# A change to a kernel

A Trainium2 kernel in Tile for eight cores. Each change is traced through the code before it is run; then its result is given, and at the end why.

## The inputs

From the reference program:

~~~python
kernel_name = 'mk_seq_preln_d2_jaxref_r8_714adf'
~~~

The reference program's inputs, by name, type and shape, before any split over the cores:

~~~text
L0_attn_x: bfloat16 [8, 512, 128]
L0_attn_w_in: bfloat16 [128, 128]
L0_attn_log_lambda: bfloat16 [128]
L0_attn_w_out: bfloat16 [128, 128]
L0_attn_D_skip: bfloat16 [128]
L0_attn_ln1_g: bfloat16 [128]
L0_attn_ln1_b: bfloat16 [128]
L0_attn_ln2_g: bfloat16 [128]
L0_attn_ln2_b: bfloat16 [128]
L0_attn_w1: bfloat16 [256, 128]
L0_attn_b1: bfloat16 [256]
L0_attn_w2: bfloat16 [128, 256]
L0_attn_b2: bfloat16 [128]
L0_ffn_router_w: bfloat16 [8, 128]
L0_ffn_w1: bfloat16 [8, 256, 128]
L0_ffn_w2: bfloat16 [8, 128, 256]
L1_attn_Wq: bfloat16 [128, 128]
L1_attn_Wk: bfloat16 [128, 128]
L1_attn_Wv: bfloat16 [128, 128]
L1_attn_Wo: bfloat16 [128, 128]
L1_ffn_gate_w: bfloat16 [128, 8]
L1_ffn_bias: bfloat16 [8]
L1_ffn_up_w: bfloat16 [8, 128, 512]
L1_ffn_up_b: bfloat16 [8, 512]
L1_ffn_down_w: bfloat16 [8, 512, 128]
L1_ffn_down_b: bfloat16 [8, 128]
L1_ffn_sw_up: bfloat16 [128, 512]
L1_ffn_sb_up: bfloat16 [512]
L1_ffn_sw_down: bfloat16 [512, 128]
L1_ffn_sb_down: bfloat16 [128]
~~~

## The kernel

This version passes the check below. Parts that the changes do not touch are left out, as marked.

~~~python
import concourse.bass as bass
from concourse import mybir
from concourse.replica_groups import get_cc_xor_peer_info
F32 = mybir.dt.float32
BF = mybir.dt.bfloat16
I32 = mybir.dt.int32
U32 = mybir.dt.uint32
AF = mybir.ActivationFunctionType
OP = mybir.AluOpType
AX = mybir.AxisListType
PSUM = bass.MemoryType.PSUM
EPS = 1e-5
LNEXP = "natural_log_exp_and_others"
GELU = "gelu_and_others"
def input_shard_spec():
    return {"L0_attn_x": (("core_a", "core_b", "hbm"), None, None)}
def kernel(tc, ins, outs):
    body(tc, ins, outs)
def body(tc, ins, outs):
    nc = tc.nc
    out = outs[0]
    ENG = mybir.EngineType
    md = tc.manual_schedule(engines={ENG.Activation, ENG.SP, ENG.PE, ENG.DVE})
    md.__enter__()
    mc = tc.manual_schedule(engines={ENG.Pool})
    mc.__enter__()
    T = 512
    NT = 4
    with (
        tc.tile_pool(name="const", bufs=1) as cp,
        tc.tile_pool(name="act", bufs=1) as ap,
        tc.tile_pool(name="work", bufs=2) as wp,
    ):
        x_nat = cp.tile([128, NT, 128], BF, name="x_nat")
        wa = cp.tile([128, 6, 128], BF, name="wa")
        fw1T = cp.tile([128, 1, 2048], BF, name="fw1T")
        fw2T = cp.tile([128, 2, 1024], BF, name="fw2T")
        upw = cp.tile([128, 9, 512], BF, name="upw")
        dww = cp.tile([128, 9, 4, 128], BF, name="dww")
        nc.sync.dma_start(x_nat[:], ins["L0_attn_x"][:].rearrange("b (n p) d -> p (b n) d", p=128))
        nc.scalar.dma_start(wa[:, 0, :], ins["L0_attn_w_in"][:])
        nc.sync.dma_start(wa[:, 1, :], ins["L0_attn_w_out"][:])
        nc.sync.dma_start(wa[:, 2:4, :], ins["L0_attn_w1"][:].rearrange("(c p) d -> p c d", p=128))
        nc.sync.dma_start(wa[:, 4:6, :], ins["L0_attn_w2"][:].rearrange("p (c d) -> p c d", c=2))
        wq4 = cp.tile([128, 4, 128], BF, name="wq4")
        for i, nme in enumerate(["L1_attn_Wq", "L1_attn_Wk", "L1_attn_Wv", "L1_attn_Wo"]):
            nc.sync.dma_start(wq4[:, i, :], ins[nme][:])
        nc.sync.dma_start_transpose(fw1T[:], ins["L0_ffn_w1"][:].rearrange("e f d -> (e f) d"))
        nc.sync.dma_start_transpose(fw2T[:], ins["L0_ffn_w2"][:].rearrange("e h f -> (e h) f"))
        nc.sync.dma_start(upw[:, 8, :], ins["L1_ffn_sw_up"][:])
        ubc = cp.tile([128, 9, 512], BF, name="ubc")
        nc.sync.dma_start(ubc[:, 8, :], ins["L1_ffn_sw_up"][:][0:1, :].to_broadcast([128, 512]))
        nc.sync.dma_start(ubc[:, 0:8, :], ins["L1_ffn_up_w"][:][:, 0:1, :].rearrange("e h i -> h e i").to_broadcast([128, 8, 512]))
        nc.sync.dma_start(dww[:, 8, :, :], ins["L1_ffn_sw_down"][:].rearrange("(c p) h -> p c h", p=128))
        nc.sync.dma_start(upw[:, 0:8, :], ins["L1_ffn_up_w"][:].rearrange("e h i -> h e i"))
        nc.sync.dma_start(dww[:, 0:8, :, :].rearrange("p e c h -> p (e c) h"), ins["L1_ffn_down_w"][:].rearrange("e (c p) h -> p (e c) h", p=128))
        vca = cp.tile([128, 4], BF, name="vca")
        vcb = cp.tile([128, 4], BF, name="vcb")
        def col(eng, tl, i, nme, w=1):
            eng.dma_start(tl[:, i:i + w], ins[nme][:].rearrange("(w d) -> d w", w=w), allow_slow_non_contiguous=True)
        col(nc.scalar, vca, 0, "L0_attn_ln1_g")
        col(nc.scalar, vca, 1, "L0_attn_ln1_b")
        nc.scalar.preload_act_table_set(LNEXP)
        eps1 = cp.tile([128, 1], F32, name="eps1")
        nc.vector.memset(eps1[:], EPS)
        eps2 = cp.tile([128, 1], F32, name="eps2")
        nc.vector.memset(eps2[:], EPS * EPS / (1 + EPS))
        pri = cp.tile([1, 8], F32, name="pri")
        for e in range(8):
            nc.vector.memset(pri[:, e:e + 1], e / 16)
        wz = cp.tile([128, 128], BF, name="wz")
        nc.vector.memset(wz[:], 0.0)
        ident = cp.tile([128, 128], BF, name="ident")
        nc.gpsimd.memset(ident[:], 0.0)
        nc.gpsimd.affine_select(ident[:], ident[:], [[-1, 128]], OP.not_equal, 1.0, base=0, channel_multiplier=1)
        col(nc.gpsimd, vca, 2, "L0_attn_log_lambda")
        col(nc.gpsimd, vca, 3, "L0_attn_D_skip")
        col(nc.gpsimd, vcb, 0, "L0_attn_ln2_g")
        col(nc.gpsimd, vcb, 1, "L0_attn_ln2_b")
        lmn = cp.tile([128, 2], F32, name="lmn")
        nc.gpsimd.tensor_scalar(lmn[:, 0:1], vca[:, 2:3], 0.0, None, OP.min)
        nc.gpsimd.tensor_scalar(lmn[:, 1:2], vca[:, 2:3], -1.0, 0.0, OP.mult, OP.min)
        col(nc.gpsimd, vcb, 2, "L0_attn_b1", 2)
        b2r = cp.tile([1, 128], BF, name="b2r")
        nc.gpsimd.dma_start(b2r[:], ins["L0_attn_b2"][:].rearrange("(o d) -> o d", o=1))
        ones = cp.tile([1, 128], BF, name="ones")
        nc.vector.memset(ones[:], 1.0)
        vrow = cp.tile([8, 128], BF, name="vrow")
        nc.gpsimd.dma_start(vrow[:], ins["L0_ffn_router_w"][:])
        gw = cp.tile([128, 8], BF, name="gw")
        nc.gpsimd.dma_start(gw[:], ins["L1_ffn_gate_w"][:])
        gwb = cp.tile([128, 8], BF, name="gwb")
        nc.gpsimd.dma_start(gwb[:], ins["L1_ffn_gate_w"][:][0:1, :].to_broadcast([128, 8]))
        gbias = cp.tile([1, 8], BF, name="gbias")
        nc.gpsimd.dma_start(gbias[:], ins["L1_ffn_bias"][:].rearrange("(o d) -> o d", o=1))
        dbias = cp.tile([9, 128], BF, name="dbias")
        nc.gpsimd.dma_start(dbias[0:8, :], ins["L1_ffn_down_b"][:])
        nc.gpsimd.dma_start(dbias[8:9, :], ins["L1_ffn_sb_down"][:].rearrange("(o d) -> o d", o=1))
        cmask = cp.tile([128, 128], BF, name="cmask")
        nc.gpsimd.memset(cmask[:], 0.0)
        nc.gpsimd.affine_select(cmask[:], cmask[:], [[-1, 128]], OP.is_ge, -1e30, base=0, channel_multiplier=1)
        VA = ap.tile([128, NT, 16, 9], BF, name="VA")
        nc.gpsimd.memset(VA[:], 1.0)
        gm = cp.tile([128, 4], BF, name="gm")
        nc.gpsimd.memset(gm[:], 0.0)
        for g in range(4):
            nc.gpsimd.memset(gm[32 * g:32 * g + 32, g:g + 1], 1.0)
        nhalf = cp.tile([128, 1], F32, name="nhalf")
        nc.gpsimd.memset(nhalf[:], -0.5)
        vc = cp.tile([128, 8], F32, name="vc")
        g1, b1l, lgl, Dsk, g2 = (vc[:, i:i + 1] for i in range(5))
        def stats(srcs, nme):
            n = len(srcs)
            st = wp.tile([128, n, 6], F32, name="st_" + nme)
            mv = wp.tile([128, n, 2], F32, name="mv_" + nme)
            for i, s in enumerate(srcs):
                nc.vector.bn_stats(st[:, i, :], s)
                nc.vector.bn_aggr(mv[:, i, :], st[:, i, :])
            return mv
        def rstd(mv, n, nme, eps=None):
            r = wp.tile([128, n], F32, name="r_" + nme)
            nc.scalar.activation(r[:], mv[:, :, 1], AF.Ln, bias=(eps or eps1)[:])
            nc.scalar.activation(r[:], r[:], AF.Exp, scale=-0.5)
            return r
        def norm(dst, src, mv, r, i, eng=None):
            (eng or nc.vector).tensor_scalar(dst, src, mv[:, i, 0:1], r[:, i:i + 1], OP.subtract, OP.mult)
        rwT = cp.tile([128, 8], BF, name="rwT")
        wqT = cp.tile([128, 4, 128], BF, name="wqT")
        wkm = cp.tile([128, 4, 128], BF, name="wkm")
        nc.gpsimd.memset(wkm[:], 0.0)
        z1T = ap.tile([128, T], BF, name="z1T")
        acc = ap.tile([128, NT, 128], F32, name="acc")
        waT = cp.tile([128, 6, 128], BF, name="waT")
        with tc.tile_pool(name="psA", bufs=1, space=PSUM) as pa:
            def pt(shape=None, dt=F32):
                return pa.tile(shape or [128, 512], dt, name="pa", tag="pa", bufs=4)
            wt2 = pa.tile([128, 1024], BF, name="wt2")
            wmt = pa.tile([128, 512], F32, name="wm")
            def fl(n):
                for _ in range(n):
                    nc.tensor.matmul(wmt[:, 0:128], wz[:], wz[:], start=True, stop=True, skip_group_check=True)
            H = (0, 1)
            zr = ap.tile([128, NT, 128], BF, name="zr")
            z0 = ap.tile([128, NT, 128], BF, name="z0")
            st0 = wp.tile([128, NT, 6], F32, name="st0")
            mv0 = wp.tile([128, NT, 2], F32, name="mv0")
            r2 = wp.tile([128, NT], F32, name="r2")
            r1 = wp.tile([128, NT], F32, name="r1")
            g1p = cp.tile([128, 1], F32, name="g1p")
            dgD = cp.tile([128, 128], BF, name="dgD")
            nmr = cp.tile([128, NT], F32, name="nmr")
            lsum = cp.tile([128, 1], F32, name="lsum")
            lam2 = cp.tile([128, 2], F32, name="lam2")
            woT = cp.tile([128, 128], BF, name="woT")
            w1g = cp.tile([128, 2, 128], BF, name="w1g")
            b1p = cp.tile([128, 2], F32, name="b1p")
            fl(24)
            wt1 = pt([128, 1024], BF)
            nc.tensor.transpose(wt1[:, 0:128], wa[:, 0, :], ident[:])
            nc.tensor.transpose(wt1[:, 128:256], wa[:, 1, :], ident[:])
            for h in H:
                for t in (2 * h, 2 * h + 1):
# ... lines 163 to 165 left out
                hs = slice(2 * h, 2 * h + 2)
                nc.scalar.activation(r2[:, hs], mv0[:, hs, 1], AF.Ln, bias=eps2[:])
                if h == 0:
                    nc.scalar.activation(lmn[:], lmn[:], AF.Exp)
                nc.scalar.activation(r2[:, hs], r2[:, hs], AF.Exp, scale=-0.5)
            nc.scalar.activation(r1[:], mv0[:, :, 1], AF.Ln, bias=eps1[:])
            nc.scalar.activation(r1[:], r1[:], AF.Exp, scale=-0.5)
            nc.vector.tensor_copy(vc[:, 0:4], vca[:])
            nc.vector.tensor_scalar(g1p[:], vca[:, 0:1], float((1 + EPS) ** -0.5), None, OP.mult)
            nc.vector.tensor_add(lsum[:], lmn[:, 0:1], lmn[:, 1:2])
            zps = []
            fl(6)
            for i in range(2):
                nc.tensor.transpose(wt2[:, i * 128:(i + 1) * 128], wa[:, 2 + i, :], ident[:])
            fl(2)
            for h in H:
                zp = pt([128, 1024], BF)
                for i in range(2):
# ... lines 184 to 187 left out
                    if t == 1:
                        nc.vector.tensor_scalar(lam2[:], lmn[:], lsum[:], None, OP.mult)
                    nc.tensor.transpose(zp[:, i * 128:(i + 1) * 128], zr[:, t, :], ident[:])
                    fl(1)
                zps.append(zp)
            nc.vector.tensor_copy(waT[:, 0, :], wt1[:, 0:128])
            nc.vector.scalar_tensor_tensor(nmr[:], mv0[:, :, 0], -1.0, r1[:], OP.mult, OP.mult)
            nc.vector.tensor_scalar(woT[:], wt1[:, 128:256], lam2[:, 1:2], None, OP.mult)
            nc.vector.tensor_scalar(dgD[:], ident[:], Dsk, None, OP.mult)
            us = []
            for h in H:
                u = ap.tile([128, 256], BF, name="u%d" % h)
                nc.scalar.activation(u[:], zps[h][:, 0:256], AF.Identity, bias=b1l, scale=g1p[:])
                us.append(u)
            hps = [pa.tile([128, 4, 128], F32, name="hp", tag="hp", bufs=2) for _ in H]
            ys = []
            prev = 0.0
            for h in H:
                up = pt()
                nc.tensor.matmul(up[:, 0:256], waT[:, 0, :], us[h][:], start=True, stop=True)
                y = ap.tile([128, 256], BF, name="ys%d" % h)
                nc.vector.tensor_tensor_scan(y[:], lam2[:, 0:1].to_broadcast([128, 256]), up[:, 0:256], prev, OP.mult, OP.add)
                prev = y[:, 255:256]
                ys.append(y)
                if h == 0:
                    fl(2)
                    for i in range(2, 4):
                        nc.tensor.transpose(wt2[:, i * 128:(i + 1) * 128], wa[:, 2 + i, :], ident[:])
            for t in range(NT):
                nc.scalar.activation(z0[:, t, :], x_nat[:, t, :], AF.Identity, bias=nmr[:, t:t + 1], scale=r1[:, t:t + 1])
            for i in range(4):
                nc.tensor.transpose(wt2[:, (4 + i) * 128:(5 + i) * 128], wq4[:, i, :], ident[:])
            nc.scalar.copy(waT[:, 2:6, :].rearrange("p a b -> p (a b)"), wt2[:, 0:512])
            fl(4)
            mvh = [wp.tile([128, 2, 2], F32, name="mvh%d" % h) for h in H]
            sth = [wp.tile([128, 2, 6], F32, name="sth%d" % h) for h in H]
            rh = [wp.tile([128, 2], F32, name="rh%d" % h) for h in H]
            for h in H:
                hp = hps[h]
                for i in range(2):
                    sl = slice(i * 128, (i + 1) * 128)
                    nc.tensor.matmul(hp[:, i, :], us[h][:, sl], dgD[:], start=i == 0, stop=False, skip_group_check=True)
                nc.tensor.matmul(hp[:, 0:2, :], ident[:], z0[:, 2 * h:2 * h + 2, :], start=False, stop=False, skip_group_check=True)
                if h == 0:
                    fl(2)
                for i in range(2):
                    sl = slice(i * 128, (i + 1) * 128)
                    nc.tensor.matmul(hp[:, i, :], ys[h][:, sl], woT[:], start=False, stop=True, skip_group_check=True)
                for i in range(2):
                    nc.vector.bn_stats(sth[h][:, i, :], hp[:, i, :])
                for i in range(2):
                    nc.vector.bn_aggr(mvh[h][:, i, :], sth[h][:, i, :])
                nc.scalar.activation(rh[h][:], mvh[h][:, :, 1], AF.Ln, bias=eps1[:])
                nc.scalar.activation(rh[h][:], rh[h][:], AF.Exp, scale=-0.5)
            psb = pt()
            for c in range(2):
                nc.tensor.matmul(psb[:, c:c + 1], waT[:, 2 + c, :], vcb[:, 1:2], start=True, stop=True)
            rps = pt([128, 1024], BF)
            nc.tensor.transpose(rps[:, 0:8], vrow[:], ident[0:8, 0:8])
            nc.scalar.copy(wqT[:].rearrange("p a b -> p (a b)"), wt2[:, 512:1024])
            nc.scalar.copy(rwT[:], rps[:, 0:8])
            nc.vector.tensor_copy(vc[:, 4:8], vcb[:])
            nc.vector.tensor_scalar(w1g[:], waT[:, 2:4, :], g2, None, OP.mult)
            for j in range(4):
                nc.gpsimd.tensor_copy(wkm[:, j, :].rearrange("p (g j d) -> p g j d", g=4, j=4)[:, :, j, :],
# ... lines 253 to 256 left out
            for h in H:
                h2 = ap.tile([128, 2, 128], BF, name="h2%d" % h)
                hq = pt([128, 1024], BF)
                for i in range(2):
                    norm(h2[:, i, :], hps[h][:, i, :], mvh[h], rh[h], i)
                    nc.tensor.transpose(hq[:, i * 128:(i + 1) * 128], h2[:, i, :], ident[:])
                    fl(2)
                nc.tensor.matmul(hps[h][:, 0:2, :], ident[:], x_nat[:, 2 * h:2 * h + 2, :], start=False, stop=False, skip_group_check=True)
                nc.tensor.matmul(hps[h][:, 0:2, :], ones[:], b2r[:].unsqueeze(1).to_broadcast([1, 2, 128]), start=False, stop=False, skip_group_check=True)
                h2T = ap.tile([128, 256], BF, name="h2T%d" % h)
# ... lines 267 to 269 left out
            for h in H:
                hid = [ap.tile([128, 256], BF, name="hid%d%d" % (h, c)) for c in range(2)]
# ... lines 272 to 281 left out
            for h in H:
# ... lines 283 to 285 left out
                stz = wp.tile([128, 2, 6], F32, name="stz%d" % h)
                mv = wp.tile([128, 2, 2], F32, name="mvz%d" % h)
# ... lines 288 to 296 left out
            for h in H:
                z1 = ap.tile([128, 2, 128], BF, name="z1%d" % h)
# ... lines 299 to 310 left out
        def stats_mv(h, nme):
            return (wp.tile([128, 2, 6], F32, name="st_%s%d" % (nme, h)), wp.tile([128, 2, 2], F32, name="mv_%s%d" % (nme, h)))
        with tc.tile_pool(name="psB", bufs=1, space=PSUM, reuse_waits="tile") as pb:
            def p2():
                return pb.tile([128, 2, 512], F32, name="p2", tag="p2", bufs=3)
            def p1(dt=F32):
                return pb.tile([128, 512] if dt == F32 else [128, 1024], dt, name="p1", tag="p1", bufs=2)
            hps, yps = [], {}
            def b_up(e):
                hp = p2()
                for h in range(2) if e == 0 else ():
                    for c in range(2):
                        nc.tensor.matmul(hp[:, c, h * 256:(h + 1) * 256], fw1T[:, 0, c * 128:(c + 1) * 128], z1T[:, h * 256:(h + 1) * 256],
                                         start=True, stop=True)
                for c in range(2) if e else ():
                    nc.tensor.matmul(hp[:, c, :], fw1T[:, 0, e * 256 + c * 128:e * 256 + (c + 1) * 128], z1T[:], start=True, stop=True)
                hps.append(hp)
            def b_down(e):
                ha = wp.tile([128, 2, T], BF, name="ha", bufs=3)
                nc.scalar.activation(ha[:], hps[e][:], AF.Gelu)
                yp = p1()
                for t in range(NT):
                    for c in range(2):
                        nc.tensor.matmul(yp[:, t * 128:(t + 1) * 128], ha[:, c, t * 128:(t + 1) * 128],
                                         fw2T[:, c, e * 128:(e + 1) * 128], start=c == 0, stop=c == 1)
                yps[e] = yp
            def b_add(e, ts):
                for t in ts:
                    nc.vector.scalar_tensor_tensor(acc[:, t, :], yps[e][:, t * 128:(t + 1) * 128], gate[:, t, e:e + 1], acc[:, t, :], OP.mult, OP.add)
# ... lines 340 to 343 left out
            lg = ap.tile([128, NT, 8], F32, name="lg")
            nc.vector.tensor_copy(lg[:].rearrange("p a b -> p (a b)"), lgp[:, 0:32])
            b_up(1)
            mx = ap.tile([128, NT, 8], F32, name="mx")
            for t in range(NT):
                nc.vector.max(mx[:, t, :], lg[:, t, :])
            m12 = ap.tile([128, NT], F32, name="m12")
            nc.vector.tensor_add(m12[:], mx[:, :, 0], mx[:, :, 1])
            mk = ap.tile([128, NT, 8], F32, name="mk")
            nc.vector.tensor_tensor(mk[:], lg[:], mx[:, :, 1:2].to_broadcast([128, NT, 8]), OP.is_ge)
            dl = ap.tile([128, NT, 8], F32, name="dl")
            nc.vector.scalar_tensor_tensor(dl[:], m12[:].unsqueeze(2).to_broadcast([128, NT, 8]), -0.5, lg[:], OP.mult, OP.add)
            tg = ap.tile([128, NT, 8], F32, name="tg")
            gate = ap.tile([128, NT, 8], F32, name="gate")
# ... lines 358 to 368 left out
            def statc(h):
                st, mv = stats_mv(h, "c")
                for i in range(2):
                    nc.vector.bn_stats(st[:, i, :], acc[:, 2 * h + i, :])
                for i in range(2):
                    nc.vector.bn_aggr(mv[:, i, :], st[:, i, :])
                mvs.append(mv)
            wb = p2()
            for _ in range(8):
                nc.tensor.matmul(wb[:, 0, :], ident[:], z1T[:], start=True, stop=True, skip_group_check=True)
            b_add(6, (0, 1))
            b_add(7, (0, 1))
# ... lines 381 to 383 left out
            z2n = [ap.tile([128, 128], BF, name="z2n%d" % t) for t in range(NT)]
# ... lines 385 to 388 left out
        x3 = ap.tile([128, NT, 128], F32, name="x3")
        z3h = [ap.tile([128, 256], BF, name="z3h%d" % h) for h in range(2)]
        evd = [nc.dram_tensor("evd%d" % h, [7, 2, 128, 128], BF) for h in range(2)]
        zts = [ap.tile([128, 128], BF, name="zts%d" % t) for t in range(NT)]
        for t in range(NT):
            nc.gpsimd.memset(zts[t][:, 0:1], 1.0)
        gwd = cp.tile([128, 8], F32, name="gwd")
        gwh = cp.tile([128, 8], BF, name="gwh")
        gwl = cp.tile([128, 8], BF, name="gwl")
# ... lines 398 to 406 left out
        with tc.tile_pool(name="psM", bufs=1, space=PSUM, reuse_waits="tile") as pmm:
            def pm(dt=F32):
                return pmm.tile([128, 512] if dt == F32 else [128, 1024], dt, name="pm", tag="pm", bufs=1)
            def po():
                return pmm.tile([128, 512], F32, name="po", tag="po", bufs=1)
            psS = tc.tile_pool(name="psS", bufs=1, space=PSUM, reuse_waits="tile")
            pc = psS.__enter__()
            def psu():
                return pc.tile([128, 2, 512], F32, name="psu", tag="psu", bufs=3)
            AC, VC = nc.scalar.copy, nc.vector.tensor_copy
            z2h = [ap.tile([128, 256], BF, name="z2h%d" % h) for h in range(2)]
            QT = [ap.tile([128, 256], BF, name="QT%d" % h) for h in range(2)]
            KT = ap.tile([128, 4, T], BF, name="KT")
            def z2T(h, eng):
                zp = pm(BF)
                for i in range(2):
                    nc.tensor.transpose(zp[:, i * 128:(i + 1) * 128], z2n[2 * h + i][:], ident[:])
                eng(z2h[h][:], zp[:, 0:256])
            def q_mm(h, dst):
                nc.tensor.matmul(dst, wqT[:, 0, :], z2h[h][:], start=True, stop=True)
            def k_mm(h, a, dst):
                for i in range(2):
                    nc.tensor.matmul(dst[:, i * 256:(i + 1) * 256], wkm[:, 2 * a + i, :], z2h[h][:], start=True, stop=True)
            def v_mm(h, dst):
                for i in range(2):
                    nc.tensor.matmul(dst[:, i * 128:(i + 1) * 128], z2h[h][:, i * 128:(i + 1) * 128], wqT[:, 2, :], start=True, stop=True)
            def q_cp(h, src):
                nc.vector.tensor_scalar(QT[h][:], src, float(8 ** -0.5), None, OP.mult)
            def k_cp(h, a, src, eng):
                eng(KT[:, 2 * a:2 * a + 2, h * 256:(h + 1) * 256], src.rearrange("p (i w) -> p i w", i=2))
            def v_cp(h, src, eng):
                eng(VA[:, 2 * h:2 * h + 2, :, 0:8], src.rearrange("p (t h d) -> p t h d", t=2, h=16))
            QM = {t: ap.tile([128, 4, 128], BF, name="QM%d" % t) for t in range(NT)}
            def q_mask(t):
                nc.gpsimd.tensor_tensor(QM[t][:], QT[t // 2][:, (t % 2) * 128:(t % 2 + 1) * 128].unsqueeze(1).to_broadcast([128, 4, 128]),
                                        gm[:].unsqueeze(2).to_broadcast([128, 4, 128]), OP.mult)
            z2T(0, AC)
            ka, kb, k1, s0 = pm(), psu(), psu(), psu()[:, 0, :]
            qp = po()
            for _ in range(3):
                nc.tensor.matmul(s0, ident[:], z1T[:], start=True, stop=True, skip_group_check=True)
            q_mm(0, qp[:, 0:256])
            nc.tensor.matmul(ka[:, 0:256], wkm[:, 0, :], z2h[0][:], start=True, stop=True)
            nc.tensor.matmul(kb[:, 0, 0:256], wkm[:, 1, :], z2h[0][:], start=True, stop=True)
            k_mm(0, 1, k1[:, 0, :])
            q_cp(0, qp[:, 0:256])
            nc.scalar.copy(KT[:, 0, 0:256], ka[:, 0:256])
            nc.vector.tensor_copy(KT[:, 1, 0:256], kb[:, 0, 0:256])
            vp = po()
            v_mm(0, vp[:, 0:256])
            nc.tensor.matmul(s0, ident[:], z1T[:], start=True, stop=True, skip_group_check=True)
            s1 = psu()[:, 0, :]
            q_mask(1)
            rs.append(rstd(mvs[1], 2, "c1"))
            k_cp(0, 1, k1[:, 0, :], AC)
            v_cp(0, vp[:, 0:256], AC)
            for t in (2, 3):
                norm(z2n[t][:], acc[:, t, :], mvs[1], rs[1], t - 2)
            pts = {}
            sk = [0]
            hooks = {}
            tl = {}
            def units(qt):
                W = (qt + 1) * 128
                hpb = 512 // W
                nb = 4 // hpb
                nm = wp.tile([128, 16], F32, name="nm")
                nm0 = wp.tile([128, 16], F32, name="nm0", bufs=1)
                P = wp.tile([128, 16, W], BF, name="P%d" % qt, bufs=1)
                PT = wp.tile([128, 16 * (qt + 1), 128], BF, name="PT%d" % qt, bufs=1)
                pts[qt] = PT
                for b in range(nb):
                    n4 = 4 * hpb
                    for a in range(2):
                        if qt == 2:
                            for g in range(2):
                                gg = 2 * a + g
                                p = b * 4 + gg
                                sv = ps1()[:, 0:W]
                                nc.tensor.matmul(sv, QM[qt][:, gg, :], KT[:, b, 0:W], start=True, stop=False, skip_group_check=True)
                                nc.tensor.matmul(sv[:, W - 128:W], ident[:], cmask[:], start=False, stop=True, skip_group_check=True)
                                nc.vector.tensor_reduce(nm[:, p:p + 1], sv, AX.X, OP.max, negate=True)
                                nc.scalar.activation(P[:, p, :], sv, AF.Exp, bias=nm[:, p:p + 1])
                            after(qt, b, a, P, PT, n4)
                            continue
                        first = sk[0] == 0
                        if first:
                            svs = [u.rearrange("p (i w) -> p i w", w=W) for u in (s0, s1)]
                        else:
                            sv = psu()[:, :, 0:hpb * W].rearrange("p g (i w) -> p g i w", w=W)
                            svs = [sv[:, g] for g in range(2)]
                        for g in range(2):
                            gg = 2 * a + g
                            gs = slice(32 * gg, 32 * gg + 32)
                            for i in range(hpb):
                                if first:
                                    nc.tensor.matmul(svs[g][:, i, :], QT[0][gs, 128:256], KT[gs, b * hpb + i, 0:W],
                                                     start=i == 0, stop=False, skip_group_check=True, tile_position=(32 * gg, 0))
                                else:
                                    nc.tensor.matmul(svs[g][:, i, :], QM[qt][:, gg, :], KT[:, b * hpb + i, 0:W], start=i == 0, stop=False, skip_group_check=True)
                            nc.tensor.matmul(svs[g][:, :, W - 128:W], ident[:], cmask[:].unsqueeze(1).to_broadcast([128, hpb, 128]),
                                             start=False, stop=True, skip_group_check=True)
                        p0 = (b * 4 + 2 * a) * hpb
                        if not first:
                            nc.vector.tensor_reduce(nm[:, p0:p0 + 2 * hpb].rearrange("p (g i) -> p g i", g=2), sv, AX.X, OP.max, negate=True)
                        for g in range(2):
                            nmx = nm0 if first and g else nm
                            if first:
                                nc.vector.tensor_reduce(nmx[:, g * hpb:(g + 1) * hpb], svs[g], AX.X, OP.max, negate=True)
                            for i in range(hpb):
                                p = p0 + g * hpb + i
                                nc.scalar.activation(P[:, p, :], svs[g][:, i, :], AF.Exp, bias=nmx[:, p:p + 1])
                        after(qt, b, a, P, PT, n4)
            def after(qt, b, a, P, PT, n4):
                if a == 1:
                    nc.sync.dma_start_transpose(PT[:, b * n4 * (qt + 1):(b + 1) * n4 * (qt + 1), :],
                                                P[:, b * n4:(b + 1) * n4, :].rearrange("p h w -> p (h w)"))
                for hk in hooks.get(sk[0], []):
                    hk()
                sk[0] += 1
            def warm(tile_, n):
                for _ in range(n):
                    nc.tensor.matmul(tile_[:], ident[:], KT[:, 0, :], start=True, stop=True, skip_group_check=True)
            def tPV(qt, b, dst=None):
                hpb = 512 // ((qt + 1) * 128)
                PT = pts[qt]
                if b == 0:
                    tl["o", qt] = dst or po()
                o = tl["o", qt]
                for g in range(4):
                    for i in range(hpb):
                        p = (b * 4 + g) * hpb + i
                        h = 4 * g + b * hpb + i
                        for kt in range(qt + 1):
                            nc.tensor.matmul(o[:, h * 9:h * 9 + 9], PT[:, p * (qt + 1) + kt, :], VA[:, kt, h, :],
                                             start=b == 0 and g == 0 and i == 0 and kt == 0, stop=kt == qt, skip_group_check=True)
            def tN(qt):
                tNa(qt)
                tNb(qt)
            def tNa(qt):
                ov = tl["o", qt][:, 0:144].rearrange("p (h d) -> p h d", h=16)
                rc = wp.tile([128, 16], F32, name="rc")
                nc.vector.reciprocal(rc[:], ov[:, :, 8])
                tl["r", qt] = ov, rc
            def tNb(qt):
                ov, rc = tl["r", qt]
                on = wp.tile([128, 16, 8], BF, name="on")
                nc.vector.tensor_mul(on[:], ov[:, :, 0:8], rc[:].unsqueeze(2).to_broadcast([128, 16, 8]))
                tl["on", qt] = on
            def tT(qt, eng=None):
                op_ = pm(BF)
                nc.tensor.transpose(op_[:, 0:128], tl["on", qt][:].rearrange("p h d -> p (h d)"), ident[:])
                oT = wp.tile([128, 128], BF, name="oT")
                (eng or VC)(oT[:], op_[:, 0:128])
                tl["oT", qt] = oT
            def tX(qt, act=False, split=False):
                wo = pm()
                nc.tensor.matmul(wo[:, 0:128], tl["oT", qt][:], wqT[:, 3, :], start=True, stop=True)
                nc.vector.tensor_add(x3[:, qt, :], acc[:, qt, :], wo[:, 0:128])
                mv = stats([x3[:, qt, :]], "t")
                zt = zts[qt]
                if act:
                    r = rstd(mv, 1, "t")
                    tl["n", qt] = lambda: norm(zt[:, 1:128], x3[:, qt, 1:128], mv, r, 0)
                    return
                r = wp.tile([128, 1], F32, name="r_t2")
                nc.gpsimd.tensor_scalar(r[:], mv[:, 0, 1:2], EPS, None, OP.add)
                nc.gpsimd.tensor_tensor(r[:], r[:], nhalf[:], OP.pow)
                tl["n", qt] = lambda: norm(zt[:, 1:128], x3[:, qt, 1:128], mv, r, 0, None if split else nc.gpsimd)
                if not split:
                    tl["n", qt]()
            TL = [[1, 3], [0, 2]]
            WHERE = {t: (h, i) for h in range(2) for i, t in enumerate(TL[h])}
            def tZ(qt):
                h, i = WHERE[qt]
                zq = pm(BF)
                nc.tensor.transpose(zq[:, 0:128], zts[qt][:], ident[:])
                nc.vector.tensor_copy(z3h[h][:, i * 128:(i + 1) * 128], zq[:, 0:128])
            h1 = {}
            def h1b():
                h1["qv"], h1["k"] = po(), pm()
                q_mm(1, h1["qv"][:, 0:256])
                k_mm(1, 0, h1["k"][:])
                q_cp(1, h1["qv"][:, 0:256])
                q_mask(3)
                q_mask(0)
                q_mask(2)
                k_cp(1, 0, h1["k"][:], AC)
            def h1c():
                k = pm()
                k_mm(1, 1, k[:])
                k_cp(1, 1, k[:], VC)
            def h1d():
                v_mm(1, h1["qv"][:, 256:512])
                v_cp(1, h1["qv"][:, 256:512], VC)
            hooks.update({
                0: [lambda: z2T(1, VC)],
                1: [h1b],
                3: [h1c],
                4: [h1d],
                8: [lambda: tPV(1, 0)],
                9: [lambda: tPV(1, 1)],
                12: [lambda: tN(1)],
                13: [lambda: tT(1), lambda: tPV(3, 0), lambda: tPV(3, 1)],
                14: [lambda: tX(1), lambda: tPV(3, 2)],
                15: [lambda: tPV(3, 3)],
                16: [lambda: tN(3), lambda: tZ(1)],
                17: [lambda: tT(3, AC)],
                19: [lambda: tX(3, True)],
                20: [lambda: tl["n", 3](), lambda: warm(pm(), 4)],
                21: [lambda: tZ(3), lambda: tPV(2, 0), lambda: warm(pm(), 4)],
            })
            for qt in (1, 3, 0):
                units(qt)
            psS.__exit__(None, None, None)
            psS = tc.tile_pool(name="psT", bufs=1, space=PSUM, reuse_waits="tile")
            pc1 = psS.__enter__()
            def ps1():
                return pc1.tile([128, 512], F32, name="ps1", tag="ps1", bufs=6)
            units(2)
            nc.scalar.preload_act_table_set(GELU)
            psS.__exit__(None, None, None)
            psD = tc.tile_pool(name="psD", bufs=1, space=PSUM, reuse_waits="tile")
            pd = psD.__enter__()
            def d2():
                return pd.tile([128, 2, 512], F32, name="d2", tag="d2", bufs=2)
            def d1():
                return pd.tile([128, 512], F32, name="d1", tag="d1", bufs=2)
            mines = [ap.tile([128, 128], BF, name="mine%d" % t) for t in range(NT)]
            SH = 8
            st = [{}, {}]
            def route_mm(h):
                z3 = z3h[h]
                lgp = pm()
                for t in range(2):
                    nc.tensor.matmul(lgp[:, t * 8:t * 8 + 8], z3[:, t * 128:(t + 1) * 128], gwh[:], start=True, stop=False)
                    nc.tensor.matmul(lgp[:, t * 8:t * 8 + 8], z3[:, t * 128:(t + 1) * 128], gwl[:], start=False, stop=True)
                sc = wp.tile([128, 2, 8], F32, name="sc")
                nc.scalar.activation(sc[:].rearrange("p a b -> p (a b)"), lgp[:, 0:16], AF.Tanh, scale=0.5)
                w9 = wp.tile([128, 2, 9], BF, name="w9")
                nc.gpsimd.memset(w9[:, :, 8:9], 1.0)
                st[h].update(sc=sc, w9=w9, acc2=wp.tile([128, 2, 128], F32, name="acc2"))
            def route_mask(h):
                sc = st[h]["sc"]
                nc.vector.tensor_scalar(sc[:], sc[:], 0.5, 0.5, OP.mult, OP.add)
                yield
                mx2 = wp.tile([128, 2, 8], F32, name="mx2")
                for t in range(2):
                    nc.vector.max(mx2[:, t, :], sc[:, t, :])
                yield
                mk2 = wp.tile([128, 2, 8], BF, name="mk2")
                nc.vector.tensor_tensor(mk2[:], sc[:], mx2[:, :, 1:2].to_broadcast([128, 2, 8]), OP.is_ge)
                st[h].update(mx2=mx2, mk2=mk2)
                yield
            def key_mm(h, kp):
                for t in range(2):
                    nc.tensor.matmul(kp[0:1, 0:8], st[h]["w9"][:, 0, 8:9], st[h]["mk2"][:, t, :], start=t == 0, stop=t == 1)
                st[h]["kp"] = kp
            def route_idx(h):
                key = wp.tile([1, 8], F32, name="key")
                nc.vector.scalar_tensor_tensor(key[:], st[h]["kp"][0:1, 0:8], 0.0, pri[:], OP.is_gt, OP.add)
                yield
                srt = wp.tile([1, 8], F32, name="srt")
                nc.vector.max(srt[:], key[:])
                yield
                idx = wp.tile([1, 16], U32, name="idx")
                nc.vector.max_index(idx[:, 8:16], srt[:], key[:])
                nc.vector.tensor_scalar(idx[:, 0:8].bitcast(I32), srt[:], 1.0, None, OP.is_lt)
                st[h]["idx"] = idx
                yield
            def route_w(h):
                sc, mx2, w9 = st[h]["sc"], st[h]["mx2"], st[h]["w9"]
                den = wp.tile([128, 2, 1], F32, name="den")
# ... lines 680 to 683 left out
                scd = wp.tile([128, 2, 8], F32, name="scd")
                nc.vector.tensor_mul(scd[:], sc[:], den[:].to_broadcast([128, 2, 8]))
                yield
                w2g = wp.tile([128, 2, 8], F32, name="w2g")
# ... lines 688 to 692 left out
            def routerT(h):
                wtb = pm(BF)
                for t in range(2):
                    nc.tensor.transpose(wtb[0:9, t * 128:(t + 1) * 128], st[h]["w9"][:, t, :], ident[:])
                wT = wp.tile([9, 256], BF, name="wT")
                st[h]["wT"] = wT
                nc.vector.tensor_copy(wT[:], wtb[0:9, 0:256])
            def d_bias(h):
                bp = po()
                for t in range(2):
                    nc.tensor.matmul(bp[:, t * 128:(t + 1) * 128], st[h]["wT"][:, t * 128:(t + 1) * 128], dbias[:],
                                     start=t == 0, stop=True, skip_group_check=True)
                acc2 = st[h]["acc2"][:].rearrange("p a b -> p (a b)")
                nc.vector.tensor_add(acc2, acc2, bp[:, 0:256])
            gens = []
            def step(n=1):
                for _ in range(n):
                    while gens:
                        try:
                            next(gens[0])
                            break
                        except StopIteration:
                            gens.pop(0)
            def load(h):
                _, v = nc.values_load_multi_w_load_instructions(
                    st[h]["idx"][0:1, 4:12].bitcast(I32), min_val=0, max_val=7,
                    skip_runtime_bounds_check_because="comparison results and indices of the maxima of eight entries")
                st[h]["f4"], st[h]["f6"] = v[0], v[2]
                for k in range(4):
                    st[h]["v", k] = v[4 + k]
            def load2(h, k):
                _, v = nc.values_load_multi_w_load_instructions(
                    st[h]["idx"][0:1, 8 + k:10 + k].bitcast(I32), engines=[ENG.PE, ENG.DVE], min_val=0, max_val=7,
                    skip_runtime_bounds_check_because="indices of the maxima of eight entries")
                st[h]["v", k], st[h]["v", k + 1] = v
            def d_up(h, k):
                ha = wp.tile([128, 4, 256], BF, name="hb2", bufs=6)
                hp = d2()
                e = slice(SH, SH + 1) if k == SH else bass.ds(st[h]["v", k], 1)
                for c in range(4):
                    nc.tensor.matmul(hp[:, c // 2, (c % 2) * 256:(c % 2 + 1) * 256], upw[:, e, c * 128:(c + 1) * 128], z3h[h][:], start=True, stop=True)
                nc.scalar.activation(ha[:].rearrange("p (a c) t -> p a (c t)", a=2), hp[:], AF.Gelu)
                st[h]["ha", k] = ha
            def d_down(h, k, nstep=1, fill=0):
                ha, acc2, w2g = st[h]["ha", k], st[h]["acc2"], st[h].get("w2g")
                yp = d1()
                warm(yp, fill)
                e = slice(SH, SH + 1) if k == SH else bass.ds(st[h]["v", k], 1)
                for t in range(2):
                    for c in range(4):
                        nc.tensor.matmul(yp[:, t * 128:(t + 1) * 128], ha[:, c, t * 128:(t + 1) * 128], dww[:, e, c, :],
                                         start=c == 0 and t == 0, stop=c == 3, skip_group_check=True)
                if k == SH:
                    st[h]["yp"] = yp
                    return
                for t in range(2):
                    nc.vector.scalar_tensor_tensor(acc2[:, t, :], yp[:, t * 128:(t + 1) * 128], w2g[:, t, bass.ds(st[h]["v", k], 1)],
                                                   acc2[:, t, :], OP.mult, OP.add)
                    step(nstep)
            def acc_init(h):
                nc.scalar.copy(st[h]["acc2"][:].rearrange("p a b -> p (a b)"), st[h]["yp"][:, 0:256])
            def d_extra(h):
                def pair(k):
                    load2(h, k)
                    for i in range(2):
                        d_up(h, k + i)
                    for i in range(2):
                        d_down(h, k + i, 0)
                with tc.If(st[h]["f4"] == 0, preferred_fallthrough_block=False):
                    pair(4)
                    with tc.If(st[h]["f6"] == 0, preferred_fallthrough_block=False):
                        pair(6)
            def d_fin(h):
                acc2 = st[h]["acc2"]
                am = wp.tile([128, 2], F32, name="am")
                nc.vector.tensor_reduce(am[:], acc2[:], AX.X, OP.max, apply_absolute_value=True)
                yield
                nc.vector.tensor_scalar(am[:], am[:], 1e-5, None, OP.add)
                yield
                nc.vector.reciprocal(am[:], am[:])
                yield
                for t in range(2):
                    nc.vector.scalar_tensor_tensor(mines[TL[h][t]][:], acc2[:, t, :], am[:, t:t + 1], x3[:, TL[h][t], :], OP.mult, OP.add)
                    yield
            route_mm(0)
            d_up(0, SH)
            tPV(0, 0, d1())
            gens.append(route_mask(0))
            step(3)
# ... lines 782 to 845 left out
        def store(h):
            t0 = TL[h][0]
            dst = out[1:8, :, :].rearrange("r (a b p) d -> r a b (p d)", a=2, b=2)
            dst = dst[:, :, 1] if h == 0 else dst[:, :, 0]
            nc.sync.dma_start(dst, evd[h][:].rearrange("r i p d -> r i (p d)"))
        def own(t):
            nc.sync.dma_start(out[0, t * 128:(t + 1) * 128, :], mines[t][:])
        GO = TL[0] + TL[1]
# ... lines 854 to 877 left out
~~~

## The check

Each version is built for the chip and then run in the instruction-level simulator with its race detector on. The run must end, and the outputs must be finite and agree with the reference within bounds. A version can fail by a data race, a semaphore race, a deadlock, NaN or inf, wrong values, a read of memory that it has not written, or a refusal by the build. The simulator fills memory that was never written with NaN and refuses most reads of bytes that still belong to an earlier tile. Tile gives a tile its slot at its first write; tiles of one tag take their slots in the order in which the code first writes them, while other ready work may be reordered; a deadlock over slots is found when the kernel is built.

## Change 1, to the kernel above

~~~diff
--- before.py
+++ after.py
@@ -105,6 +105,9 @@
         nc.gpsimd.memset(gm[:], 0.0)
         for g in range(4):
             nc.gpsimd.memset(gm[32 * g:32 * g + 32, g:g + 1], 1.0)
+        sel = cp.tile([8, 8, 128], BF, name="sel")
+        nc.gpsimd.memset(sel[:], 0.0)
+        nc.gpsimd.affine_select(sel[:], sel[:], [[-1, 8], [0, 128]], OP.not_equal, 1.0, base=0, channel_multiplier=1)
         nhalf = cp.tile([128, 1], F32, name="nhalf")
         nc.gpsimd.memset(nhalf[:], -0.5)
         vc = cp.tile([128, 8], F32, name="vc")
@@ -479,14 +482,19 @@
                     n4 = 4 * hpb
                     for a in range(2):
                         if qt == 2:
+                            lastset = b == nb - 1 and a == 1
+                            u2 = None if lastset else psu()
+                            sgs = [psu()[:, 0, 0:W] if lastset else u2[:, g, 0:W] for g in range(2)]
+                            p = b * 4 + 2 * a
                             for g in range(2):
-                                gg = 2 * a + g
-                                p = b * 4 + gg
-                                sv = ps1()[:, 0:W]
-                                nc.tensor.matmul(sv, QM[qt][:, gg, :], KT[:, b, 0:W], start=True, stop=False, skip_group_check=True)
-                                nc.tensor.matmul(sv[:, W - 128:W], ident[:], cmask[:], start=False, stop=True, skip_group_check=True)
-                                nc.vector.tensor_reduce(nm[:, p:p + 1], sv, AX.X, OP.max, negate=True)
-                                nc.scalar.activation(P[:, p, :], sv, AF.Exp, bias=nm[:, p:p + 1])
+                                nc.tensor.matmul(sgs[g], QM[qt][:, 2 * a + g, :], KT[:, b, 0:W], start=True, stop=False, skip_group_check=True)
+                                nc.tensor.matmul(sgs[g][:, W - 128:W], ident[:], cmask[:], start=False, stop=True, skip_group_check=True)
+                                if lastset:
+                                    nc.vector.tensor_reduce(nm[:, p + g:p + g + 1], sgs[g], AX.X, OP.max, negate=True)
+                            if not lastset:
+                                nc.vector.tensor_reduce(nm[:, p:p + 2], u2[:, :, 0:W], AX.X, OP.max, negate=True)
+                            for g in range(2):
+                                nc.scalar.activation(P[:, p + g, :], sgs[g], AF.Exp, bias=nm[:, p + g:p + g + 1])
                             after(qt, b, a, P, PT, n4)
                             continue
                         first = sk[0] == 0
@@ -517,6 +525,35 @@
                                 p = p0 + g * hpb + i
                                 nc.scalar.activation(P[:, p, :], svs[g][:, i, :], AF.Exp, bias=nmx[:, p:p + 1])
                         after(qt, b, a, P, PT, n4)
+            folds = []
+            def units0():
+                P = wp.tile([128, 16, 128], BF, name="P0", bufs=1)
+                PT = wp.tile([128, 16, 128], BF, name="PT0", bufs=1)
+                pts[0] = PT
+                def fold(a, sv, nb):
+                    tp = pm(BF)
+                    nc.tensor.transpose(tp[0:8, 0:128], nb[:], ident[:])
+                    nT = wp.tile([8, 128], BF, name="nT")
+                    AC(nT[:], tp[0:8, 0:128])
+                    for g in range(2):
+                        nc.tensor.matmul(sv[:, g, :], nT[:], sel[:, 4 * g:4 * g + 4, :].rearrange("p h w -> p (h w)"), start=False, stop=True, skip_group_check=True)
+                    nc.scalar.activation(P[:, 8 * a:8 * a + 8, :].rearrange("p (g h) w -> p g (h w)", g=2), sv, AF.Exp)
+                for a in range(2):
+                    sv = psu()[:]
+                    s4 = sv.rearrange("p g (i w) -> p g i w", w=128)
+                    for g in range(2):
+                        for i in range(4):
+                            nc.tensor.matmul(s4[:, g, i, :], QM[0][:, 2 * a + g, :], KT[:, i, 0:128], start=i == 0, stop=False, skip_group_check=True)
+                        nc.tensor.matmul(s4[:, g], ident[:], cmask[:].unsqueeze(1).to_broadcast([128, 4, 128]), start=False, stop=False, skip_group_check=True)
+                    nb = wp.tile([128, 8], BF, name="nb")
+                    nc.vector.tensor_reduce(nb[:].rearrange("p (g i) -> p g i", g=2), s4, AX.X, OP.max, negate=True)
+                    folds.append(lambda a=a, sv=sv, nb=nb: fold(a, sv, nb))
+                    sk[0] += 1
+                folds[0]()
+                def last():
+                    folds[1]()
+                    nc.sync.dma_start_transpose(PT[:], P[:].rearrange("p h w -> p (h w)"))
+                return last
             def after(qt, b, a, P, PT, n4):
                 if a == 1:
                     nc.sync.dma_start_transpose(PT[:, b * n4 * (qt + 1):(b + 1) * n4 * (qt + 1), :],
@@ -606,23 +643,18 @@
                 4: [h1d],
                 8: [lambda: tPV(1, 0)],
                 9: [lambda: tPV(1, 1)],
-                12: [lambda: tN(1)],
-                13: [lambda: tT(1), lambda: tPV(3, 0), lambda: tPV(3, 1)],
-                14: [lambda: tX(1), lambda: tPV(3, 2)],
-                15: [lambda: tPV(3, 3)],
-                16: [lambda: tN(3), lambda: tZ(1)],
-                17: [lambda: tT(3, AC)],
+                14: [lambda: tl["last"](), lambda: tN(1), lambda: tT(1), lambda: tPV(3, 0), lambda: tPV(3, 1)],
+                15: [lambda: tX(1), lambda: tPV(3, 2)],
+                16: [lambda: tPV(3, 3)],
+                17: [lambda: tN(3), lambda: tZ(1)],
+                18: [lambda: tT(3, AC)],
                 19: [lambda: tX(3, True)],
                 20: [lambda: tl["n", 3](), lambda: warm(pm(), 4)],
                 21: [lambda: tZ(3), lambda: tPV(2, 0), lambda: warm(pm(), 4)],
             })
-            for qt in (1, 3, 0):
-                units(qt)
-            psS.__exit__(None, None, None)
-            psS = tc.tile_pool(name="psT", bufs=1, space=PSUM, reuse_waits="tile")
-            pc1 = psS.__enter__()
-            def ps1():
-                return pc1.tile([128, 512], F32, name="ps1", tag="ps1", bufs=6)
+            units(1)
+            units(3)
+            tl["last"] = units0()
             units(2)
             nc.scalar.preload_act_table_set(GELU)
             psS.__exit__(None, None, None)
~~~

### Trace

1. Hunks in order.
   - Hunk 1 adds `sel`, an [8, 8, 128] BF tile in `cp`, written by a Pool memset and a Pool `affine_select`.
   - Hunk 2 rewrites the `qt == 2` branch. `ps1()` (six single banks) gives way to `psu()` (tag `psu`, bufs 3, two banks each). Touches `nm`, `P2`, `QM[2]`, `KT`.
   - Hunk 3 adds `units0()` with `fold`. It touches `P0`, `PT0`, the new tags `nb` and `nT`, one `pm` tile per fold, and two `psu` tiles.
   - Hunk 4 moves hooks: 12 and 13 vanish, 14 to 18 are refilled, and 14 calls `tl["last"]`.
   - Hunk 4 also replaces the loop over (1, 3, 0), drops pool `psT` and `ps1`, and keeps a single `psS` exit.

2. `sel` values. The predicate is p - i with `[[-1, 8], [0, 128]]` and `channel_multiplier=1`. Where it is not zero the memset 0.0 stays; at p == i the fill 1.0 lands, across all 128 columns. So row k of `sel` is one in block k and zero elsewhere. Both instructions use partitions 0 to 7, SBUF only, which Pool can reach. All bytes are written before any matmul reads them.

3. Step counting. `units(1)`: W = 256, hpb = 2, nb = 2, so `sk` runs 0 to 3. `units(3)`: W = 512, hpb = 1, nb = 4, so 4 to 11. `units0` adds 1 twice without calling hooks: 12, 13. `units(2)`: W = 384, hpb = 512 // 384 = 1, nb = 4, so 14 to 21. Could a hook be lost? The table no longer has keys 12 or 13, and 14 to 21 all fall in `units(2)`. `tl["last"]` is assigned before `units(2)` begins, so hook 14 finds it.

4. PSUM room. `pm` 1 bank, `po` 1 bank, `psu` 3 x 2 = 6: eight in total. Without `psT` nothing else is open. Later `psD` needs 2 x 2 + 2 = 6 after `psS.__exit__`, again eight. The bank count fits exactly.

5. Slots of `psu`, by hand. `units0` a = 0 takes a slot X, a = 1 takes Y, and step 14 of `units(2)` takes Z. X is freed by the Exp in `folds[0]()`, which is written before step 14. Y is freed by the Exp in `folds[1]()`, written in hook 14, after step 14's Exps.
   Step 15 needs a slot: X is free. Step 16 needs Y or Z; both last readers come earlier in the code. Could the build find a cycle? The transpose of fold 1 waits for `nb` on VectorE, which waits only for a = 1 scores already queued. Step 14 waits for a slot from `units(3)`, not for Y. No wait points forward.
   At the last step, b = 3 and a = 1, two `psu()` tiles are made and each is written at bank half 0. Their predecessors are earlier pairs, all read by earlier Exps. No cycle there either.

6. The single `pm` slot. Fold 0 takes it; the prior user is `h1c` at hook 3, drained by `k_cp(1, 1, k[:], VC)`. In hook 14 fold 1 takes it, drained by `AC(nT[:], ...)`, then `tT(1)` takes it. Each tile's last reader precedes the next tile's first write.
   `po`: `tPV(1, 0)` at 8 holds it; `tN(1)` in hook 14 makes both reads; only then does `tPV(3, 0)` take it. `tN(3)` at 17 precedes `tPV(2, 0)` at 21. That order holds. `tX(1)` at 15 follows `tT(1)` at 14, `tZ(1)` at 17 follows `tX(1)`, and `tX(3, True)` at 19 follows `tT(3, AC)` at 18.

7. Accumulation in `units0`. In each bank, i = 0 has `start=True` and clears the bits of the whole bank; i = 1, 2, 3 find bits clear and overwrite; `cmask` adds over all 512 columns. The fold matmul, `start=False`, adds where bits are set, which is every column. Could another matmul clear these bits before fold 1? Only a `start=True` in Y's two banks could, and Y still belongs to a = 1, while step 14 writes Z. The bits survive. The Trainium skill's PSUM page permits a synchronised read of a partial sum in the middle of a group, which is what the `tensor_reduce` between `stop=False` and the fold does.

8. Ordering of fold against the reduce. The fold matmul uses `nT`, copied from `tp`, transposed from `nb`, written by the reduce. The chain itself puts the write after the read of `s4`. The K = 8 matmul uses a different row extent from the K = 128 `cmask` matmul on the same bank; could they run together as two row tiles? That same chain through VectorE and ScalarE comes between them, so the earlier group has been completed and read. The Exp then reads after both g matmuls through Tile's tracking.

9. Fold arithmetic. lhsT `nT` is [8, 128], rhs is [8, 512], out is [128, 512], one bank. Row q, block h receives `nb[q, 4g + h]`. The reduce writes `nb` as (g i), so index 4g + i is the negated maximum of exactly that block. P row 8a + 4g + i equals the old p0 + g*hpb + i with p0 = 2a * 4. `tPV(0, 0, ...)` uses p = 4g + i over four g, consistent.
   Does bf16 rounding of the maximum harm the result? The shift is the same for every column of one row and head, and `VA` column 8 is ones, so the denominator carries it too and `tNb` divides it out. Exp's argument at the maximum is no longer exactly 0 but about 2^-9 of the maximum's size, far from overflow. Masked entries stay near -1e30 and give 0.

10. Operand rules. `nb` is BF and goes to a transpose with BF `ident` and BF PSUM output, count 128, unit step, even. The reduce writes BF to SBUF, so the 4-byte PSUM write rule is not involved. Is a bf16 reduce output refused as low-precision accumulation? The operation is `OP.max`, which selects and does not accumulate. The Trainium skill does not say what the builder checks; this stays a residual risk. ScalarE reads [128, 2, 512] from PSUM, 1024 elements, below 4K, and writes `P` as a legal contiguous view.

11. The `units(2)` values. `u2[:, g, 0:W]` starts one bank per g, the mask adds on columns 256 to 383, and the reduce over `u2[:, :, 0:W]` gives [128, 2] for `nm[:, p:p + 2]`. First trip p = 0, middle b = 2, a = 0 gives p = 8, last p = 14 with single columns 14 and 15. Exp uses `bias=nm[:, p + g:p + g + 1]`, always written. Columns 384 to 511 and the unused halves of the last two tiles are never read.

12. `PT0`. The DMA transpose sits in `last()`, after both Exps that fill `P[:, 0:8]` and `P[:, 8:16]`. It is on `nc.sync`, like the other transposes. Its reader `tPV(0, 0, d1())` comes after `units(2)`. `nb` and `nT` have two buffers and two uses each, so neither tag waits. New SBUF is about 2 KiB for `sel` plus small tiles, while the `psT` removal changes PSUM only; growth is small.

13. Left-out lines. Lines 782 to 845 might name removed helpers, but the printed part shows `ps1` used only in the replaced branch.

14. Weighing. No printed line gives a fault. The riskiest new access is the late `start=False` matmul of fold 1 into Y; slot ownership until its own Exp closes it, with step 14 on the third `psu` slot. The remaining doubt is a builder objection to the bf16 `OP.max` output. The forecast is that the version passes.

Verdict before the run: it passes the check (chance of passing: 82 in 100).

### Result

The version passed the check.

## Why change 1 passed

A near version deadlocked:

~~~text
concourse.bass_interp.DeadlockException: Deadlock detected!
Core 0, ins I-1029, BassTilePoolBoundary (release boundary of pool psS) from kernel.py::653 deadlocked waiting for instruction I-1051, InstMatmult from kernel.py::534 to complete in instruction I-1029
Core 0, ins I-1029, BassTilePoolBoundary (release boundary of pool psS) from kernel.py::653 deadlocked waiting for instruction I-1052, InstMatmult from kernel.py::534 to complete in instruction I-1029
Core 0, ins I-1029, BassTilePoolBoundary (release boundary of pool psS) from kernel.py::653 deadlocked waiting for instruction I-1053, InstActivation from kernel.py::535 to complete in instruction I-1029
[cut]
~~~

From that version to this one:

~~~diff
--- before.py
+++ after.py
@@ -483,12 +483,17 @@
                     for a in range(2):
                         if qt == 2:
+                            lastset = b == nb - 1 and a == 1
+                            u2 = None if lastset else psu()
+                            sgs = [psu()[:, 0, 0:W] if lastset else u2[:, g, 0:W] for g in range(2)]
+                            p = b * 4 + 2 * a
                             for g in range(2):
-                                gg = 2 * a + g
-                                p = b * 4 + gg
-                                sv = ps1()[:, 0:W]
-                                nc.tensor.matmul(sv, QM[qt][:, gg, :], KT[:, b, 0:W], start=True, stop=False, skip_group_check=True)
-                                nc.tensor.matmul(sv[:, W - 128:W], ident[:], cmask[:], start=False, stop=True, skip_group_check=True)
-                                nc.vector.tensor_reduce(nm[:, p:p + 1], sv, AX.X, OP.max, negate=True)
-                                nc.scalar.activation(P[:, p, :], sv, AF.Exp, bias=nm[:, p:p + 1])
+                                nc.tensor.matmul(sgs[g], QM[qt][:, 2 * a + g, :], KT[:, b, 0:W], start=True, stop=False, skip_group_check=True)
+                                nc.tensor.matmul(sgs[g][:, W - 128:W], ident[:], cmask[:], start=False, stop=True, skip_group_check=True)
+                                if lastset:
+                                    nc.vector.tensor_reduce(nm[:, p + g:p + g + 1], sgs[g], AX.X, OP.max, negate=True)
+                            if not lastset:
+                                nc.vector.tensor_reduce(nm[:, p:p + 2], u2[:, :, 0:W], AX.X, OP.max, negate=True)
+                            for g in range(2):
+                                nc.scalar.activation(P[:, p + g, :], sgs[g], AF.Exp, bias=nm[:, p + g:p + g + 1])
                             after(qt, b, a, P, PT, n4)
                             continue
@@ -651,9 +656,4 @@
             units(3)
             tl["last"] = units0()
-            psS.__exit__(None, None, None)
-            psS = tc.tile_pool(name="psT", bufs=1, space=PSUM, reuse_waits="tile")
-            pc1 = psS.__enter__()
-            def ps1():
-                return pc1.tile([128, 512], F32, name="ps1", tag="ps1", bufs=6)
             units(2)
             nc.scalar.preload_act_table_set(GELU)
~~~

The version holds because the second fold, deferred through `tl["last"] = units0()`, runs while pool `psS` is still open. `folds[1]` keeps a `psu` tile alive past the end of `units0()`: its `start=False` matmuls and its Exp are written only in hook 14, which `after` runs inside `units(2)`. In this version `units(2)` draws on `psu()` from the same pool, and `psS.__exit__(None, None, None)` comes after it, so the tile's last readers precede the release in the code.

The near version kept `psS.__exit__(None, None, None)`, `psT` and `ps1` between `units0()` and `units(2)`. Its message shows the release boundary of pool psS, I-1029, waiting for matmuls I-1051 and I-1052 and activation I-1053, all with higher ids; likely these are the second fold's two g matmuls and its Exp. The boundary needs accessors that come after it, and those likely stand behind it in in-order queues or behind `psT` tiles that need the released banks. The rule comes from the message: a pool's release waits for every accessor of its tiles, so none may be written after the exit where it stands behind a later pool's tiles that need the released banks.

With one pool, three `psu` slots also suffice: fold 0 frees one before step 14, and step 14 writes the third while the deferred tile keeps its own.

On a chip. No chip run of this version is shown, and a pass in the simulator leaves that open.

The trace in hindsight. The forecast was right. Steps 5 and 7 decided it: slots recounted as fold 0's freed, the deferred tile's held, step 14 on the third, with no wait pointing forward. Step 2 worked out the `sel` values, row k one in block k and zero elsewhere, as well as Pool legality, and both hold; step 4's eight banks recount, 1 + 1 + 6. Step 1 lists that the `psT` pool is dropped and a single `psS` exit kept, but no step says that the old exit would have stood before the second fold's reads; that link is missing. Step 3's counts, 0 to 3, 4 to 11, 12 and 13, 14 to 21, recount. The pass settles step 10's doubt over the bf16 `OP.max` reduce at the build. Step 13 rested partly on left-out lines.

To carry over. When work on a pool's tile is deferred into a closure or hook, check that the pool's exit is written after the place where the closure actually runs, and that enough slots of the tag remain while that tile stays live.
